# A change to a kernel

A Trainium2 kernel in raw Bass. Each change is traced through the code before it is run; then its result is given, and at the end why.

## The inputs

From the reference program:

~~~python
kernel_name = 'mk_recurrent_d1_jaxref_r8_30087e'
_drawn_inputs = setup_inputs
def setup_inputs(seed: int=0):
    np.random.seed(seed)
    _w = jnp.asarray
    def _L0_attn_setup():
        import jax, jax.numpy as jnp
        import numpy as np
        N_HEAD = 16
        N_EMBD = 128
        HEAD_DIM = N_EMBD // N_HEAD
        ROPE_BASE = 10000.0
        def _rotary_cos_sin(T, dim, dtype=jnp.float32):
            inv_freq = 1.0 / ROPE_BASE ** (jnp.arange(0, dim, 2, dtype=jnp.float32) / dim)
            freqs = jnp.arange(T, dtype=jnp.float32)[:, None] * inv_freq[None, :]
            cos = jnp.cos(freqs).astype(jnp.bfloat16).astype(dtype)
            sin = jnp.sin(freqs).astype(jnp.bfloat16).astype(dtype)
            return (cos[None, :, None, :], sin[None, :, None, :])
        def _apply_rotary(x, cos, sin):
            d = x.shape[3] // 2
            x1, x2 = (x[..., :d], x[..., d:])
            y1 = x1 * cos + x2 * sin
            y2 = -x1 * sin + x2 * cos
            return jnp.concatenate([y1, y2], axis=3).astype(x.dtype)
        key = jax.random.key(seed)
        ks = jax.random.split(key, 8)
        B, T, C = (2, 256, N_EMBD)
        scale = C ** (-0.5)
        x = jax.random.normal(ks[0], (B, T, C), dtype=jnp.float32)
        Wq1 = jax.random.normal(ks[1], (C, C), dtype=jnp.float32) * scale
        Wk1 = jax.random.normal(ks[2], (C, C), dtype=jnp.float32) * scale
        Wq2 = jax.random.normal(ks[3], (C, C), dtype=jnp.float32) * scale
        Wk2 = jax.random.normal(ks[4], (C, C), dtype=jnp.float32) * scale
        Wv = jax.random.normal(ks[5], (C, C), dtype=jnp.float32) * scale
        Wout = jax.random.normal(ks[6], (C, C), dtype=jnp.float32) * scale
        return {'x': x, 'Wq1': Wq1, 'Wk1': Wk1, 'Wq2': Wq2, 'Wk2': Wk2, 'Wv': Wv, 'Wout': Wout}
    _L0_attn_in = _L0_attn_setup()
    def _L0_ffn_setup():
        import jax, jax.numpy as jnp
        import numpy as np
        B, T, D, E, K = (4, 256, 128, 8, 2)
        key = jax.random.key(seed)
        k1, k2, k3 = jax.random.split(key, 3)
        x = jax.random.normal(k1, (B, T, D), dtype=jnp.float32)
        Wg = jax.random.normal(k2, (D, E), dtype=jnp.float32) * (1.0 / np.sqrt(D))
        lim = float(np.sqrt(6.0 / (D + D)))
        We = jax.random.uniform(k3, (E, D, D), dtype=jnp.float32, minval=-lim, maxval=lim)
        return {'x': x, 'Wg': Wg, 'We': We}
    _L0_ffn_in = _L0_ffn_setup()
    _d = {'L0_attn_x': _L0_attn_in['x'], 'L0_attn_Wq1': _L0_attn_in['Wq1'], 'L0_attn_Wk1': _L0_attn_in['Wk1'], 'L0_attn_Wq2': _L0_attn_in['Wq2'], 'L0_attn_Wk2': _L0_attn_in['Wk2'], 'L0_attn_Wv': _L0_attn_in['Wv'], 'L0_attn_Wout': _L0_attn_in['Wout'], 'L0_ffn_Wg': _L0_ffn_in['Wg'], 'L0_ffn_We': _L0_ffn_in['We']}
    _x0 = _d['L0_attn_x']
    _d['L0_attn_x'] = jax.random.normal(jax.random.fold_in(jax.random.key(seed), 1), (8, 512, 128), dtype=_x0.dtype)
    del _x0
    return _d
def setup_inputs(seed=0):
    import zlib
    import numpy as np
    out = dict(_drawn_inputs(seed))
    spreads = {}
    factors = {}
    for name, (base, spread) in spreads.items():
        noise = np.random.default_rng([zlib.crc32(name.encode()), seed]).standard_normal(out[name].shape)
        drawn = base * np.exp(spread * noise) if base else spread * noise
        out[name] = jnp.asarray(drawn.astype(out[name].dtype))
    for name, factor in factors.items():
        out[name] = (out[name] * factor).astype(out[name].dtype)
    return out
~~~

## The kernel

This version passes the check below.

~~~python
from contextlib import ExitStack
import concourse.bass as bass
from concourse import mybir
P = 128
C = 128
H = 16
D = 8
E = 8
T = 512
SUB = 64
NSUB = P // SUB
GH = 32 // D
NG = H // GH
ZF = D * D
BANK = 512
HB = BANK // ZF
EB = BANK // C
NCH = T // P
EPS = 1e-5
TOPK_EPS = 1e-9
ALU = mybir.AluOpType
ACT = mybir.ActivationFunctionType
AX = mybir.AxisListType
F32 = mybir.dt.float32
U32 = mybir.dt.uint32
C_ID = 0
C_CAUSAL = C_ID + P
C_HEAD = C_CAUSAL + SUB
C_IOTA = C_HEAD + GH
C_TRIG = C_IOTA + E
C_POW = C_TRIG + NCH * 2 * D
C_ALL = C_POW + 1
def attention_moe_kernel(nc, x, wq1, wk1, wq2, wk2, wv, wout, wg, we, consts, out):
    B = x.shape[0]
    N = B * NCH
    x_rows = x.rearrange("b (c p) d -> b p c d", p=P)
    out_rows = out.rearrange("b (c p) d -> (b c) p d", p=P)
    with ExitStack() as ctx:
        def sb(name, shape, dt=F32):
            return ctx.enter_context(nc.sbuf_tensor(name, shape, dt))
        def two(name, shape, dt=F32):
            return [sb(f"{name}{i}", shape, dt) for i in range(2)]
        def sem(name):
            return ctx.enter_context(nc.semaphore(name))
        def sem2(name):
            return [sem(f"{name}{i}") for i in range(2)]
        cst = sb("cst", [P, C_ALL])
        w_raw = sb("w_raw", [P, 6, C])
        w_qk = sb("w_qk", [P, 4 * C])
        w_vl = sb("w_vl", [P, C + E])
        w_outT = sb("w_outT", [P, C])
        w_e = sb("w_e", [P, E, C])
        x_sb = sb("x_sb", [P, N, C])
        stats = sb("stats", [P, 6])
        mv = sb("mv", [P, 2])
        vare = sb("vare", [P, 1])
        rstd = sb("rstd", [P, 1])
        xn = two("xn", [P, C])
        xnT = two("xnT", [P, P])
        trig = sb("trig", [P, 2, 4 * C])
        rot = two("rot", [P, 4 * C])
        vl = two("vl", [P, C + E])
        kv = two("kv", [P, H * ZF])
        k2T = two("k2T", [P, P])
        q2T = two("q2T", [P, P])
        q2Th = two("q2Th", [P, GH, P])
        s2m = two("s2m", [P, H, SUB])
        dS = two("dS", [P, NSUB, GH * ZF])
        S_lo = [sb(f"S_lo{c}", [P, GH * ZF]) for c in range(NCH)]
        S_mid = [sb(f"S_mid{c}", [P, GH * ZF]) for c in range(NCH)]
        qZ = sb("qZ", [P, H * ZF])
        y = sb("y", [P, C])
        yT = sb("yT", [P, P])
        wF = sb("wF", [P, E, C])
        f = two("f", [P, C])
        th = two("th", [P, C])
        g = two("g", [P, C])
        sg = two("sg", [P, C])
        res = two("res", [P, C])
        top = sb("top", [P, 8])
        idx = sb("idx", [P, 8], U32)
        idf = sb("idf", [P, 2])
        lm = sb("lm", [P, E])
        eg = sb("eg", [P, E])
        zsum = sb("zsum", [P, 1])
        oh = sb("oh", [P, E])
        oh2 = sb("oh2", [P, E])
        me = sb("me", [P, E])
        msum = sb("msum", [P, 1])
        den = sb("den", [P, 1])
        rden = sb("rden", [P, 1])
        wgt = sb("wgt", [P, E])
        bank01 = ctx.enter_context(nc.psum_tensor("bank01", [P, 2, BANK], F32))
        bank = [bank01[:, 0, :], bank01[:, 1, :]]
        bank += [ctx.enter_context(nc.psum_tensor(f"bank{i}", [P, BANK], F32)) for i in range(2, 8)]
        p_qk = p_tt = bank[0]
        p_vl = bank[1]
        p_ds = bank01[:, :, 0:GH * ZF]
        p_f = [bank[2], bank[3]]
        p_y = bank[2]
        p_out = bank[3]
        p_s2 = [bank[4], bank[5]]
        p_z = [bank[6], bank[7]]
        cst_in, w_in, wge_in = sem("cst_in"), sem("w_in"), sem("wge_in")
        x0_in, x_in = sem("x0_in"), sem("x_in")
        wT_mm, wT_ready = sem("wT_mm"), sem("wT_ready")
        stats_ok, mv_ok, vare_ready = sem("stats_ok"), sem("mv_ok"), sem("vare_ready")
        rstd_ready, xn_ready = sem("rstd_ready"), sem("xn_ready")
        qk_mm, vl_mm, tt_mm, ds_mm = sem("qk_mm"), sem("vl_mm"), sem("tt_mm"), sem("ds_mm")
        f_mm, s2_mm, z_mm = sem2("f_mm"), sem2("s2_mm"), sem2("z_mm")
        s2_first, z_first = sem2("s2_first"), sem2("z_first")
        y_mm, out_mm = sem("y_mm"), sem("out_mm")
        xnT_ready, vl_ready, tt_ready, yT_ready = sem("xnT_ready"), sem("vl_ready"), sem("tt_ready"), sem("yT_ready")
        eg_ready, th_ready = sem("eg_ready"), sem("th_ready")
        trig_ready, rot_ready, kv_ready = sem("trig_ready"), sem("rot_ready"), sem("kv_ready")
        s2m_ready, qZ_ready, wF_ready = sem2("s2m_ready"), sem2("qZ_ready"), sem2("wF_ready")
        dS_ready, mid_ready, lo_ready = sem("dS_ready"), sem("mid_ready"), sem("lo_ready")
        y_ready, f_ready, g_ready = sem("y_ready"), sem("f_ready"), sem("g_ready")
        sg_ready, res_ready = sem("sg_ready"), sem("res_ready")
        top_ok, idx_ok, idf_ok, lm_ready = sem("top_ok"), sem("idx_ok"), sem("idf_ok"), sem("lm_ready")
        oh_ok, oh2_ok, me_ok, den_ok, rden_ok, wgt_ok = (
            sem("oh_ok"), sem("oh2_ok"), sem("me_ok"), sem("den_ok"), sem("rden_ok"), sem("wgt_ok"))
        out_dma = sem2("out_dma")
        ident = cst[:, C_ID:C_ID + P]
        def steps(eng, step):
            for i in range(NCH + 1):
                step(lambda k, i=i: i + k, i % NCH, first=i == 0, last=False)
            with eng.Fori(1, B - 1) as b:
                seen = {}
                def at(k):
                    if k not in seen:
                        seen[k] = eng.snap(b * NCH + k)
                    return seen[k]
                for k in range(-1, NCH + 4):
                    if k >= 0:
                        at(k)
                for i in range(1, NCH + 1):
                    step(lambda k, i=i: at(i + k), i % NCH, first=False, last=False)
            for i in range(N - NCH + 1, N):
                step(lambda k, i=i: i + k, i % NCH, first=False, last=i == N - 1)
        block = ctx.enter_context(nc.Block())
        @block.sync
        def _(sp):
            sp.dma_start(cst[:, :], consts).then_inc(cst_in, 16)
            sp.dma_start(x_sb[:, 0:NCH, :], x_rows[0]).then_inc(x0_in, 16)
            for i, w in enumerate((wq1, wk1, wq2, wk2, wv, wout)):
                sp.dma_start(w_raw[:, i, :], w).then_inc(w_in, 16)
            sp.dma_start(w_vl[:, C:C + E], wg).then_inc(wge_in, 16)
            sp.dma_start(w_e[:, :, :], we.rearrange("e d m -> d e m")).then_inc(wge_in, 16)
            for b in range(1, B):
                sp.dma_start(x_sb[:, b * NCH:(b + 1) * NCH, :], x_rows[b]).then_inc(x_in, 16)
            def store(at, c, first, last):
                sp.wait_ge(res_ready, at(1))
                o = out_rows[at(0)] if first or last or isinstance(at(0), int) else out_rows[bass.ds(at(0), 1)].rearrange("o p d -> (o p) d")
                sp.dma_start(o, res[c % 2][:, :]).then_inc(out_dma[c % 2], 16)
            steps(sp, store)
            for p in range(2):
                sp.wait_ge(out_dma[p], 16 * (N // 2))
        @block.tensor
        def _(pe):
            pe.wait_ge(cst_in, 16)
            pe.wait_ge(w_in, 96)
            for i in range(6):
                dst = bank[i // 4][:, (i % 4) * C:(i % 4 + 1) * C]
                pe.transpose(dst, w_raw[:, i, :], ident).then_inc(wT_mm, 1)
            def transpose_x(at, p):
                pe.wait_ge(xn_ready, at(1))
                return pe.transpose(p_tt[:, 2 * P:3 * P], xn[p][:, :], ident)
            def project(at, c):
                p = c % 2
                pe.wait_ge(xnT_ready, at(1))
                pe.wait_ge(dS_ready, at(0))
                pe.matmul(p_qk[:, :], xnT[p][:, :], w_qk[:, :], start=True, stop=True).then_inc(qk_mm, 1)
                pe.matmul(p_vl[:, 0:C + E], xnT[p][:, :], w_vl[:, :], start=True, stop=True).then_inc(vl_mm, 1)
            def experts(at, c, half):
                if half == 0:
                    pe.wait_ge(yT_ready, at(-1))
                else:
                    pe.wait_ge(sg_ready, at(-1))
                pe.matmul(p_f[half][:, :], xnT[c % 2][:, :], w_e[:, half * EB:(half + 1) * EB, :],
                          start=True, stop=True).then_inc(f_mm[half], 1)
            def transposes(at, c, more):
                p = c % 2
                pe.wait_ge(rot_ready, at(1))
                pe.transpose(p_tt[:, 0:P], rot[p][:, 3 * C:4 * C], ident)
                mm = pe.transpose(p_tt[:, P:2 * P], rot[p][:, 2 * C:3 * C], ident)
                if more:
                    mm = transpose_x(lambda k: at(k + 1), 1 - p)
                mm.then_inc(tt_mm, 1)
            def increments(at, c):
                p = c % 2
                for u in range(NSUB):
                    rows = slice(u * SUB, (u + 1) * SUB)
                    for gr in range(NG):
                        mm = pe.matmul(p_ds[32 * gr:32 * gr + 32, u, :],
                                       rot[p][rows, 3 * C + 32 * gr:3 * C + 32 * gr + 32],
                                       kv[p][rows, gr * GH * ZF:(gr + 1) * GH * ZF],
                                       start=True, stop=True, skip_group_check=True)
                mm.then_inc(ds_mm, 1)
            def scores(at, c, gi, more):
                p = c % 2
                for half in range(2):
                    gr = gi * 2 + half
                    if gr == 0:
                        pe.wait_ge(tt_ready, at(1))
                    if gi == 0:
                        pe.wait_ge(s2m_ready[half], at(0))
                    else:
                        pe.wait_ge(s2_first[half], at(1))
                    if gr == 1:
                        pe.wait_ge(kv_ready, at(1))
                        pe.wait_ge(vl_ready, at(1))
                        if more:
                            pe.wait_ge(xnT_ready, at(2))
                    rows = slice(32 * gr, 32 * gr + 32)
                    for u in range(NSUB):
                        cols = slice(u * SUB, (u + 1) * SUB)
                        mm = pe.matmul(
                            p_s2[half][cols, gi * GH * SUB:(gi + 1) * GH * SUB],
                            k2T[p][rows, cols], q2Th[p][rows, :, cols],
                            start=True, stop=True, skip_group_check=True)
                    mm.then_inc((s2_first if gi == 0 else s2_mm)[half], 1)
            def from_states(at, c):
                p = c % 2
                if c == 0:
                    pe.wait_ge(dS_ready, at(1))
                else:
                    pe.wait_ge(mid_ready, at(1))
                for gi in range(NG // 2):
                    for half in range(2):
                        if gi == 0:
                            pe.wait_ge(qZ_ready[half], at(0))
                        else:
                            pe.wait_ge(z_first[half], at(1))
                        if gi == 1 and half == 1:
                            pe.wait_ge(s2m_ready[0], at(1))
                        gr = gi * 2 + half
                        rows = slice(32 * gr, 32 * gr + 32)
                        for u in range(NSUB):
                            if c == 0 and u == 0:
                                continue
                            cols = slice(u * SUB, (u + 1) * SUB)
                            S = (S_lo[c][:, :] if u == 0 else dS[p][:, 0, :] if c == 0 else S_mid[c][:, :])
                            mm = pe.matmul(p_z[half][cols, gi * GH * ZF:(gi + 1) * GH * ZF],
                                           q2T[p][rows, cols], S[rows, :],
                                           start=(gi == 0), stop=False, skip_group_check=True)
                        if gi == 0:
                            mm.then_inc(z_first[half], 1)
            def from_block(at, c, half):
                p = c % 2
                for slot in range(HB):
                    gi, r = divmod(slot, GH)
                    h = (gi * 2 + half) * GH + r
                    for u in range(NSUB):
                        rows = slice(u * SUB, (u + 1) * SUB)
                        mm = pe.matmul(p_z[half][rows, slot * ZF:(slot + 1) * ZF],
                                       s2m[p][rows, half * HB + slot, :], kv[p][rows, h * ZF:(h + 1) * ZF],
                                       start=(c == 0 and u == 0 and slot == 0), stop=(slot == HB - 1),
                                       skip_group_check=True)
                mm.then_inc(z_mm[half], 1)
            def transpose_y(at, last):
                pe.wait_ge(y_ready, at(1))
                if not last:
                    pe.wait_ge(wF_ready[0], at(2))
                pe.transpose(p_y[:, 0:P], y[:, :], ident).then_inc(y_mm, 1)
            def project_out(at):
                pe.wait_ge(yT_ready, at(1))
                pe.matmul(p_out[:, 0:C], yT[:, :], w_outT[:, :], start=True, stop=True).then_inc(out_mm, 1)
            def now(k):
                return k
            pe.wait_ge(wT_ready, 2)
            pe.wait_ge(wge_in, 32)
            transpose_x(now, 0).then_inc(tt_mm, 1)
            project(now, 0)
            for half in range(2):
                pe.matmul(p_f[half][:, :], xnT[0][:, :], w_e[:, half * EB:(half + 1) * EB, :],
                          start=True, stop=True).then_inc(f_mm[half], 1)
            transposes(now, 0, True)
            scores(now, 0, 0, True)
            increments(now, 0)
            scores(now, 0, 1, True)
            def step(at, c, first, last):
                def nxt(k):
                    return at(k + 1)
                m = (c + 1) % NCH
                if not first:
                    pe.wait_ge(wF_ready[1], at(1))
                    project_out(lambda k: at(k - 1))
                if not last:
                    project(nxt, m)
                from_states(at, c)
                from_block(at, c, 0)
                pe.wait_ge(s2m_ready[1], at(1))
                if not last:
                    more = not (isinstance(at(0), int) and at(0) == N - 2)
                    transposes(nxt, m, more)
                    experts(nxt, m, 0)
                from_block(at, c, 1)
                if not last:
                    scores(nxt, m, 0, more)
                    increments(nxt, m)
                    experts(nxt, m, 1)
                    scores(nxt, m, 1, more)
                transpose_y(at, last)
                if last:
                    pe.wait_ge(wF_ready[1], at(1))
                    project_out(at)
            steps(pe, step)
        @block.scalar
        def _(act):
            act.wait_ge(wT_mm, 4)
            nc.scalar.copy(w_qk[:, :], bank[0][:, :]).then_inc(wT_ready, 1)
            act.wait_ge(wT_mm, 6)
            nc.scalar.copy(w_outT[:, :], bank[1][:, C:2 * C])
            nc.scalar.copy(w_vl[:, 0:C], bank[1][:, 0:C]).then_inc(wT_ready, 1)
            def copy_xT(at, c):
                nc.scalar.copy(xnT[c % 2][:, :], p_tt[:, 2 * P:3 * P]).then_inc(xnT_ready, 1)
            def front(at, c, more):
                p = c % 2
                act.wait_ge(vl_mm, at(1))
                nc.scalar.copy(vl[p][:, :], p_vl[:, 0:C + E]).then_inc(vl_ready, 1)
                act.wait_ge(lm_ready, at(1))
                nc.scalar.activation(eg[:, :], lm[:, :], ACT.Exp, accum_out=zsum[:, :]).then_inc(eg_ready, 1)
                act.wait_ge(tt_mm, at(2))
                nc.scalar.copy(k2T[p][:, :], p_tt[:, 0:P])
                for r in range(GH):
                    nc.scalar.activation(q2Th[p][:, r, :], p_tt[:, P:2 * P], ACT.Copy,
                                         scale=cst[:, C_HEAD + r:C_HEAD + r + 1])
                nc.scalar.copy(q2T[p][:, :], p_tt[:, P:2 * P]).then_inc(tt_ready, 1)
                if more:
                    copy_xT(at, c + 1)
                act.wait_ge(f_ready, at(1))
                nc.scalar.activation(th[p][:, :], f[p][:, :], ACT.Tanh, scale=0.5).then_inc(th_ready, 1)
            act.wait_ge(tt_mm, 1)
            copy_xT(None, 0)
            front(lambda k: k, 0, True)
            def step(at, c, first, last):
                if not last:
                    front(lambda k: at(k + 1), (c + 1) % NCH, not (isinstance(at(0), int) and at(0) == N - 2))
                act.wait_ge(y_mm, at(1))
                if not first:
                    act.wait_ge(out_mm, at(0))
                nc.scalar.mul(yT[:, :], p_y[:, 0:P], 0.5 / (D * D)).then_inc(yT_ready, 1)
            steps(act, step)
        @block.gpsimd
        def _(pool):
            def front(at, c, first=False):
                p = c % 2
                pool.wait_ge(trig_ready, at(1))
                tr = trig[:, :, :].rearrange("p s (n a j) -> p s n a j", a=2, j=D // 2)
                ro = rot[p][:, :].rearrange("p (n a j) -> p n a j", a=2, j=D // 2)
                nc.gpsimd.tensor_tensor(ro[:, :, 0, :], tr[:, 0, :, 0, :], tr[:, 1, :, 1, :], ALU.add)
                nc.gpsimd.tensor_tensor(ro[:, :, 1, :], tr[:, 0, :, 1, :], tr[:, 1, :, 0, :],
                                        ALU.subtract).then_inc(rot_ready, 1)
                pool.wait_ge(rot_ready, at(1))
                pool.wait_ge(vl_ready, at(1))
                k1 = rot[p][:, C:2 * C].rearrange("p (h i) -> p h i", h=H)
                v = vl[p][:, 0:C].rearrange("p (h d) -> p h d", h=H)
                nc.gpsimd.tensor_tensor(
                    kv[p][:, :].rearrange("p (h i d) -> p h i d", h=H, i=D),
                    k1.unsqueeze(3).to_broadcast([P, H, D, D]),
                    v.unsqueeze(2).to_broadcast([P, H, D, D]), ALU.mult).then_inc(kv_ready, 1)
                pool.wait_ge(dS_ready, at(1))
                if c == 0:
                    nc.gpsimd.tensor_tensor(S_lo[1][:, :], dS[p][:, 0, :], dS[p][:, 1, :],
                                            ALU.add).then_inc(mid_ready, 1)
                else:
                    add = nc.gpsimd.tensor_tensor(S_mid[c][:, :], S_lo[c][:, :], dS[p][:, 0, :], ALU.add)
                    add.then_inc(mid_ready, 1)
                    if c < NCH - 1:
                        pool.wait_ge(mid_ready, at(1))
                        nc.gpsimd.tensor_tensor(S_lo[c + 1][:, :], S_mid[c][:, :], dS[p][:, 1, :], ALU.add)
            def finish(at, c):
                p = c % 2
                pool.wait_ge(sg_ready, at(1))
                if not isinstance(at(0), int) or at(0) >= 2:
                    pool.wait_ge(out_dma[p], stored(at, c))
                n = at(0)
                xs = x_sb[:, n, :] if isinstance(n, int) else x_sb[:, bass.ds(n, 1), :].rearrange("p o d -> p (o d)")
                nc.gpsimd.tensor_tensor(res[p][:, :], sg[p][:, :], xs, ALU.add).then_inc(res_ready, 1)
            def root(at):
                pool.wait_ge(vare_ready, at(1))
                nc.gpsimd.tensor_tensor(rstd[:, :], vare[:, :], cst[:, C_POW:C_POW + 1],
                                        ALU.pow).then_inc(rstd_ready, 1)
            def stored(at, c):
                n = at(0)
                if isinstance(n, int):
                    return 16 * (n // 2)
                return pool.snap((n - c % 2) * 8)
            pool.wait_ge(cst_in, 16)
            root(lambda k: k)
            root(lambda k: k + 1)
            front(lambda k: k, 0)
            def step(at, c, first, last):
                p = c % 2
                if not (isinstance(at(0), int) and at(0) >= N - 2):
                    root(lambda k: at(k + 2))
                if not last:
                    front(lambda k: at(k + 1), (c + 1) % NCH)
                if not first:
                    finish(lambda k: at(k - 1), (c - 1) % NCH)
                if last:
                    finish(at, c)
            steps(pool, step)
        @block.vector
        def _(dve):
            def x_of(at):
                n = at(0)
                return x_sb[:, n, :] if isinstance(n, int) else x_sb[:, bass.ds(n, 1), :].rearrange("p o d -> p (o d)")
            def moments(at):
                xs = x_of(at)
                nc.vector.bn_stats(stats[:, :], xs).then_inc(stats_ok, 1)
            def variance(at):
                nc.vector.bn_aggr(mv[:, :], stats[:, :]).then_inc(mv_ok, 1)
                dve.wait_ge(mv_ok, at(1))
                nc.vector.tensor_scalar(vare[:, :], mv[:, 1:2], EPS, None, ALU.add).then_inc(vare_ready, 1)
            def normalise(at, c):
                p = c % 2
                xs = x_of(at)
                dve.wait_ge(rstd_ready, at(1))
                nc.vector.tensor_scalar(xn[p][:, :], xs, mv[:, 0:1], rstd[:, 0:1], ALU.subtract,
                                        ALU.mult).then_inc(xn_ready, 1)
            def rotate(at, c, first=False):
                dve.wait_ge(qk_mm, at(1))
                if not first:
                    dve.wait_ge(rot_ready, at(0))
                tab = cst[:, C_TRIG + c * 2 * D:C_TRIG + (c + 1) * 2 * D].rearrange("p (s i) -> p s i", s=2)
                NI = 4 * H
                qk = p_qk[:, :].rearrange("p (n i) -> p n i", i=D)
                nc.vector.tensor_tensor(trig[:, :, :].rearrange("p s (n i) -> p s n i", i=D),
                                        qk.unsqueeze(1).to_broadcast([P, 2, NI, D]),
                                        tab.unsqueeze(2).to_broadcast([P, 2, NI, D]),
                                        ALU.mult).then_inc(trig_ready, 1)
            def gate(at, c):
                lg = vl[c % 2][:, C:C + E]
                nc.vector.max(top[:, :], lg).then_inc(top_ok, 1)
                dve.wait_ge(top_ok, at(1))
                nc.vector.tensor_scalar(lm[:, :], lg, top[:, 0:1], None, ALU.subtract).then_inc(lm_ready, 1)
                nc.vector.max_index(idx[:, :], top[:, :], lg).then_inc(idx_ok, 1)
                dve.wait_ge(idx_ok, at(1))
                nc.vector.tensor_copy(idf[:, :], idx[:, 0:2]).then_inc(idf_ok, 1)
                dve.wait_ge(idf_ok, at(1))
                iota = cst[:, C_IOTA:C_IOTA + E]
                nc.vector.tensor_scalar(oh[:, :], iota, idf[:, 0:1], None, ALU.is_equal).then_inc(oh_ok, 1)
                dve.wait_ge(oh_ok, at(1))
                nc.vector.scalar_tensor_tensor(oh2[:, :], iota, idf[:, 1:2], oh[:, :], ALU.is_equal,
                                               ALU.add).then_inc(oh2_ok, 1)
                dve.wait_ge(oh2_ok, at(1))
                dve.wait_ge(eg_ready, at(1))
                nc.vector.tensor_tensor_reduce(out=me[:, :], in0=oh2[:, :], in1=eg[:, :], scale=1.0,
                                               scalar=0.0, op0=ALU.mult, op1=ALU.add,
                                               accum_out=msum[:, :]).then_inc(me_ok, 1)
                dve.wait_ge(me_ok, at(1))
                nc.vector.scalar_tensor_tensor(den[:, :], zsum[:, :], TOPK_EPS, msum[:, :], ALU.mult,
                                               ALU.add).then_inc(den_ok, 1)
                dve.wait_ge(den_ok, at(1))
                nc.vector.reciprocal(rden[:, :], den[:, :]).then_inc(rden_ok, 1)
                dve.wait_ge(rden_ok, at(1))
                nc.vector.tensor_scalar(wgt[:, :], me[:, :], rden[:, 0:1], None, ALU.mult).then_inc(wgt_ok, 1)
                dve.wait_ge(wgt_ok, at(1))
            def weigh(at, half):
                dve.wait_ge(f_mm[half], at(1))
                es = slice(half * EB, (half + 1) * EB)
                nc.vector.tensor_tensor(wF[:, es, :], p_f[half][:, :].rearrange("p (e m) -> p e m", e=EB),
                                        wgt[:, es].unsqueeze(2).to_broadcast([P, EB, C]),
                                        ALU.mult).then_inc(wF_ready[half], 1)
            def sum_experts(at, c):
                for half in range(2):
                    dve.wait_ge(wF_ready[half], at(1))
                nc.vector.tensor_reduce(f[c % 2][:, :], wF[:, :, :].rearrange("p e m -> p m e"), AX.X,
                                        ALU.add).then_inc(f_ready, 1)
            def mask_state(at, c, first=False):
                p = c % 2
                dve.wait_ge(ds_mm, at(1))
                if not first:
                    dve.wait_ge(mid_ready, at(0))
                hm = cst[:, C_HEAD:C_HEAD + GH]
                nc.vector.tensor_tensor(
                    dS[p][:, :, :].rearrange("p u (r z) -> p u r z", r=GH),
                    p_ds.rearrange("p u (r z) -> p u r z", r=GH),
                    hm.unsqueeze(1).unsqueeze(3).to_broadcast([P, NSUB, GH, ZF]),
                    ALU.mult).then_inc(dS_ready, 1)
            def mask_scores(at, c):
                p = c % 2
                for half in range(2):
                    dve.wait_ge(s2_mm[half], at(1))
                    nc.vector.tensor_tensor(
                        s2m[p][:, half * HB:(half + 1) * HB, :],
                        p_s2[half][:, :].rearrange("p (h t) -> p h t", h=HB),
                        cst[:, C_CAUSAL:C_CAUSAL + SUB].unsqueeze(1).to_broadcast([P, HB, SUB]),
                        ALU.mult).then_inc(s2m_ready[half], 1)
            def times_q1(at, c, half):
                dve.wait_ge(z_mm[half], at(1))
                q1 = rot[c % 2][:, 0:C].rearrange("p (gi a ri) -> p gi a ri", a=2, ri=GH * D)
                nc.vector.tensor_tensor(
                    qZ[:, :].rearrange("p (gi a ri d) -> p gi a ri d", a=2, ri=GH * D, d=D)[:, :, half],
                    p_z[half][:, :].rearrange("p (gi ri d) -> p gi ri d", ri=GH * D, d=D),
                    q1[:, :, half, :].unsqueeze(3).to_broadcast([P, NG // 2, GH * D, D]),
                    ALU.mult).then_inc(qZ_ready[half], 1)
            def sum_y(at, first):
                for half in range(2):
                    dve.wait_ge(qZ_ready[half], at(1))
                if not first:
                    dve.wait_ge(y_mm, at(0))
                nc.vector.tensor_reduce(y[:, :].rearrange("p (h d) -> p h d", h=H),
                                        qZ[:, :].rearrange("p (h i d) -> p h d i", h=H, i=D), AX.X,
                                        ALU.add).then_inc(y_ready, 1)
            def silu(at, c):
                dve.wait_ge(th_ready, at(1))
                nc.vector.scalar_tensor_tensor(g[c % 2][:, :], th[c % 2][:, :], 1.0, f[c % 2][:, :],
                                               ALU.add, ALU.mult).then_inc(g_ready, 1)
            def gate_out(at, c):
                dve.wait_ge(out_mm, at(1))
                dve.wait_ge(g_ready, at(1))
                if isinstance(at(0), int) and at(0) >= 2:
                    dve.wait_ge(res_ready, at(-1))
                nc.vector.tensor_tensor(sg[c % 2][:, :], p_out[:, 0:C], g[c % 2][:, :],
                                        ALU.mult).then_inc(sg_ready, 1)
            def now(k):
                return k
            dve.wait_ge(x0_in, 16)
            dve.wait_ge(cst_in, 16)
            moments(now)
            dve.wait_ge(stats_ok, 1)
            variance(now)
            normalise(now, 0)
            moments(lambda k: k + 1)
            dve.wait_ge(stats_ok, 2)
            variance(lambda k: k + 1)
            normalise(lambda k: k + 1, 1)
            rotate(now, 0, True)
            dve.wait_ge(vl_ready, 1)
            gate(now, 0)
            weigh(now, 0)
            weigh(now, 1)
            sum_experts(now, 0)
            mask_scores(now, 0)
            mask_state(now, 0, True)
            dve.wait_ge(x_in, 16 * (B - 1))
            def step(at, c, first, last):
                def nxt(k):
                    return at(k + 1)
                m = (c + 1) % NCH
                more = not (isinstance(at(0), int) and at(0) >= N - 2)
                if more:
                    moments(lambda k: at(k + 2))
                    dve.wait_ge(stats_ok, at(3))
                silu(at, c)
                if more:
                    variance(lambda k: at(k + 2))
                if not last:
                    rotate(nxt, m)
                if not last:
                    dve.wait_ge(vl_ready, at(2))
                if not first:
                    gate_out(lambda k: at(k - 1), (c - 1) % NCH)
                if not last:
                    gate(nxt, m)
                if more:
                    dve.wait_ge(tt_mm, at(1))
                    normalise(lambda k: at(k + 2), c % 2)
                times_q1(at, c, 0)
                if not last:
                    weigh(nxt, 0)
                times_q1(at, c, 1)
                sum_y(at, first)
                if not last:
                    weigh(nxt, 1)
                    sum_experts(nxt, m)
                    mask_scores(nxt, m)
                    mask_state(nxt, m)
                if last:
                    gate_out(at, c)
            steps(dve, step)
_INS = ["L0_attn_x", "L0_attn_Wq1", "L0_attn_Wk1", "L0_attn_Wq2", "L0_attn_Wk2", "L0_attn_Wv", "L0_attn_Wout",
        "L0_ffn_Wg", "L0_ffn_We"]
def shape_constants():
    import ml_dtypes
    import numpy as np
    k = np.zeros((P, C_ALL), np.float32)
    p = np.arange(P)
    k[:, C_ID:C_ID + P] = np.eye(P)
    k[:, C_CAUSAL:C_CAUSAL + SUB] = np.arange(SUB)[None, :] >= (p % SUB)[:, None]
    k[:, C_HEAD:C_HEAD + GH] = (p // D % GH)[:, None] == np.arange(GH)[None, :]
    k[:, C_POW] = -0.5
    k[:, C_IOTA:C_IOTA + E] = np.arange(E)
    inv = (np.float32(1.0) / np.float32(10000.0) ** (np.arange(0, D, 2, dtype=np.float32) / np.float32(D)))
    ang = np.arange(T, dtype=np.float32)[:, None] * inv[None, :].astype(np.float32)
    for s, fn in enumerate((np.cos, np.sin)):
        tab = fn(ang.astype(np.float32)).astype(ml_dtypes.bfloat16).astype(np.float32)
        tab = np.concatenate([tab, tab], axis=1).reshape(NCH, P, D)
        for c in range(NCH):
            a = C_TRIG + c * 2 * D + s * D
            k[:, a:a + D] = tab[c]
    return k
def kernel(**inputs):
    import numpy as np
    import concourse.bacc as bacc
    from concourse import mybir as mb
    from concourse.bass_utils import run_bass_kernel_spmd
    nc = bacc.Bacc("TRN2", target_bir_lowering=False, num_devices=1)
    arrays, args = {}, []
    for name in _INS:
        a = np.ascontiguousarray(inputs[name])
        arrays[f"in_{name}"] = a
        args.append(nc.dram_tensor(f"in_{name}", a.shape, mb.dt.from_np(a.dtype), kind="ExternalInput").ap())
    k = shape_constants()
    arrays["shape_consts"] = k
    args.append(nc.dram_tensor("shape_consts", k.shape, mb.dt.from_np(k.dtype), kind="ExternalInput").ap())
    shape = inputs["L0_attn_x"].shape
    args.append(nc.dram_tensor("out_0", shape, mb.dt.float32, kind="ExternalOutput").ap())
    attention_moe_kernel(nc, *args)
    r = run_bass_kernel_spmd(nc, [arrays], core_ids=[0])
    return r.results[0]["out_0"]
~~~

## The check

Each version is built for the chip and then run in the instruction-level simulator with its race detector on. The run must end, and the outputs must be finite and agree with the reference within bounds. A version can fail by a data race, a semaphore race, a deadlock, NaN or inf, wrong values, a read of memory that it has not written, or a refusal by the build. The simulator fills memory that was never written with NaN and refuses most reads of bytes that still belong to an earlier tile.

## Change 1, to the kernel above

~~~diff
--- before.py
+++ after.py
@@ -174,9 +174,11 @@
                 pe.matmul(p_vl[:, 0:C + E], xnT[p][:, :], w_vl[:, :], start=True, stop=True).then_inc(vl_mm, 1)
             def experts(at, c, half):
                 if half == 0:
-                    pe.wait_ge(yT_ready, at(-1))
+                    if not (isinstance(at(0), int) and at(0) < 2):
+                        pe.wait_ge(yT_ready, at(-1))
                 else:
-                    pe.wait_ge(sg_ready, at(-1))
+                    if not (isinstance(at(0), int) and at(0) < 3):
+                        pe.wait_ge(sg_ready, at(-2))
                 pe.matmul(p_f[half][:, :], xnT[c % 2][:, :], w_e[:, half * EB:(half + 1) * EB, :],
                           start=True, stop=True).then_inc(f_mm[half], 1)
             def transposes(at, c, more):
@@ -263,7 +265,11 @@
                 if not last:
                     pe.wait_ge(wF_ready[0], at(2))
                 pe.transpose(p_y[:, 0:P], y[:, :], ident).then_inc(y_mm, 1)
-            def project_out(at):
+            def project_out(at, last):
+                if not last:
+                    pe.wait_ge(wF_ready[1], at(3))
+                elif isinstance(at(0), int) and at(0) == N - 1:
+                    pe.wait_ge(sg_ready, at(0))
                 pe.wait_ge(yT_ready, at(1))
                 pe.matmul(p_out[:, 0:C], yT[:, :], w_outT[:, :], start=True, stop=True).then_inc(out_mm, 1)
             def now(k):
@@ -283,28 +289,26 @@
                 def nxt(k):
                     return at(k + 1)
                 m = (c + 1) % NCH
-                if not first:
-                    pe.wait_ge(wF_ready[1], at(1))
-                    project_out(lambda k: at(k - 1))
+                more = not (isinstance(at(0), int) and at(0) >= N - 2)
                 if not last:
                     project(nxt, m)
+                    experts(nxt, m, 0)
+                    experts(nxt, m, 1)
                 from_states(at, c)
+                if not last:
+                    transposes(nxt, m, more)
                 from_block(at, c, 0)
                 pe.wait_ge(s2m_ready[1], at(1))
-                if not last:
-                    more = not (isinstance(at(0), int) and at(0) == N - 2)
-                    transposes(nxt, m, more)
-                    experts(nxt, m, 0)
+                if not first:
+                    project_out(lambda k: at(k - 1), last)
                 from_block(at, c, 1)
                 if not last:
                     scores(nxt, m, 0, more)
                     increments(nxt, m)
-                    experts(nxt, m, 1)
                     scores(nxt, m, 1, more)
                 transpose_y(at, last)
                 if last:
-                    pe.wait_ge(wF_ready[1], at(1))
-                    project_out(at)
+                    project_out(at, last)
             steps(pe, step)
         @block.scalar
         def _(act):
@@ -344,7 +348,7 @@
             steps(act, step)
         @block.gpsimd
         def _(pool):
-            def front(at, c, first=False):
+            def front(at, c, more):
                 p = c % 2
                 pool.wait_ge(trig_ready, at(1))
                 tr = trig[:, :, :].rearrange("p s (n a j) -> p s n a j", a=2, j=D // 2)
@@ -352,6 +356,8 @@
                 nc.gpsimd.tensor_tensor(ro[:, :, 0, :], tr[:, 0, :, 0, :], tr[:, 1, :, 1, :], ALU.add)
                 nc.gpsimd.tensor_tensor(ro[:, :, 1, :], tr[:, 0, :, 1, :], tr[:, 1, :, 0, :],
                                         ALU.subtract).then_inc(rot_ready, 1)
+                if more:
+                    root(lambda k: at(k + 1))
                 pool.wait_ge(rot_ready, at(1))
                 pool.wait_ge(vl_ready, at(1))
                 k1 = rot[p][:, C:2 * C].rearrange("p (h i) -> p h i", h=H)
@@ -389,14 +395,11 @@
                 return pool.snap((n - c % 2) * 8)
             pool.wait_ge(cst_in, 16)
             root(lambda k: k)
-            root(lambda k: k + 1)
-            front(lambda k: k, 0)
+            front(lambda k: k, 0, True)
             def step(at, c, first, last):
                 p = c % 2
-                if not (isinstance(at(0), int) and at(0) >= N - 2):
-                    root(lambda k: at(k + 2))
-                if not last:
-                    front(lambda k: at(k + 1), (c + 1) % NCH)
+                if not last:
+                    front(lambda k: at(k + 1), (c + 1) % NCH, not (isinstance(at(0), int) and at(0) >= N - 2))
                 if not first:
                     finish(lambda k: at(k - 1), (c - 1) % NCH)
                 if last:
@@ -527,8 +530,8 @@
             moments(lambda k: k + 1)
             dve.wait_ge(stats_ok, 2)
             variance(lambda k: k + 1)
+            rotate(now, 0, True)
             normalise(lambda k: k + 1, 1)
-            rotate(now, 0, True)
             dve.wait_ge(vl_ready, 1)
             gate(now, 0)
             weigh(now, 0)
@@ -545,38 +548,40 @@
                 if more:
                     moments(lambda k: at(k + 2))
                     dve.wait_ge(stats_ok, at(3))
-                silu(at, c)
+                if not last:
+                    rotate(nxt, m)
                 if more:
                     variance(lambda k: at(k + 2))
                 if not last:
-                    rotate(nxt, m)
-                if not last:
                     dve.wait_ge(vl_ready, at(2))
-                if not first:
-                    gate_out(lambda k: at(k - 1), (c - 1) % NCH)
+                silu(at, c)
                 if not last:
                     gate(nxt, m)
+                    weigh(nxt, 0)
+                    weigh(nxt, 1)
                 if more:
                     dve.wait_ge(tt_mm, at(1))
                     normalise(lambda k: at(k + 2), c % 2)
                 times_q1(at, c, 0)
-                if not last:
-                    weigh(nxt, 0)
+                if not first:
+                    gate_out(lambda k: at(k - 1), (c - 1) % NCH)
+                if not last:
+                    sum_experts(nxt, m)
                 times_q1(at, c, 1)
                 sum_y(at, first)
                 if not last:
-                    weigh(nxt, 1)
-                    sum_experts(nxt, m)
+                    mask_state(nxt, m)
                     mask_scores(nxt, m)
-                    mask_state(nxt, m)
                 if last:
                     gate_out(at, c)
             steps(dve, step)
 _INS = ["L0_attn_x", "L0_attn_Wq1", "L0_attn_Wk1", "L0_attn_Wq2", "L0_attn_Wk2", "L0_attn_Wv", "L0_attn_Wout",
         "L0_ffn_Wg", "L0_ffn_We"]
 def shape_constants():
-    import ml_dtypes
     import numpy as np
+    def to_bf16(a):
+        u = a.astype(np.float32).view(np.uint32)
+        return ((u + 0x7FFF + ((u >> 16) & 1)) & np.uint32(0xFFFF0000)).view(np.float32)
     k = np.zeros((P, C_ALL), np.float32)
     p = np.arange(P)
     k[:, C_ID:C_ID + P] = np.eye(P)
@@ -585,9 +590,9 @@
     k[:, C_POW] = -0.5
     k[:, C_IOTA:C_IOTA + E] = np.arange(E)
     inv = (np.float32(1.0) / np.float32(10000.0) ** (np.arange(0, D, 2, dtype=np.float32) / np.float32(D)))
-    ang = np.arange(T, dtype=np.float32)[:, None] * inv[None, :].astype(np.float32)
+    ang = np.arange(T, dtype=np.float32)[:, None] * inv[None, :]
     for s, fn in enumerate((np.cos, np.sin)):
-        tab = fn(ang.astype(np.float32)).astype(ml_dtypes.bfloat16).astype(np.float32)
+        tab = to_bf16(fn(ang))
         tab = np.concatenate([tab, tab], axis=1).reshape(NCH, P, D)
         for c in range(NCH):
             a = C_TRIG + c * 2 * D + s * D
~~~

### Trace

1. The hunks, in diff order.
- PE `experts`: half 0 (bank 2) skips the `yT_ready` wait for blocks below 2. Half 1 (bank 3) waits on `sg_ready` at(-2), skipped below 3.
- PE `project_out` gains `last`, a `wF_ready[1]` wait at at(3), and one `sg_ready` wait.
- PE `step`: both experts move up behind `project`, `transposes` moves ahead of `from_block(…, 0)`, and `project_out` moves behind it.
- Pool: `root` moves inside `front`, after the rotation.
- DVE prologue: `rotate` precedes `normalise(1)`.
- DVE `step`: `rotate`, `silu`, `weigh`, `gate_out`, `sum_experts`, and `mask_state`/`mask_scores` are reordered.
- Host: bf16 rounding is done by hand.

2. Bank 2 (`p_f[0]` and `p_y`). In step i, `experts(nxt, m, 0)` waits `yT_ready >= i`, the copy of y block i-1, which was the bank's last reader after `transpose_y(i-1)`. That transpose had itself waited `wF_ready[0] >= i+1`. With i=1 the wait is 1; with i=N-2 it is N-2.
Does the skip at i=0 leave `weigh(0,0)` unordered? `project(nxt, m)` just before waits `dS_ready >= 1`. On DVE that increment comes from `mask_state(now, 0, True)`, after `sum_experts(now, 0)`, which waited both `wF_ready`. The read is finished. Later in step i, `transpose_y` waits `wF_ready[0]` at(2) = i+2, which covers `weigh(i+1,0)`.

3. Bank 3 (`p_f[1]` and `p_out`). In step i-1 the order is experts(i,1), then project_out(i-2), read by gate_out(i-2), which brings `sg_ready` to i-1. In step i, `pe.wait_ge(sg_ready, at(-2))` is i+1-2 = i-1, an exact match.
- i=0: covered by `dS_ready >= 1`, as in step 2.
- i=1: block 2 is skipped, and step 0 issued no project_out. The last reader is weigh(1,1). `project` waits `dS_ready >= 2`, and mask_state(1) follows sum_experts(1) on DVE.
- i=2: sg_ready 1 is gate_out(0), in DVE step 1.

Inside the loop the instance test is false, so the wait always runs; the loop's first block is 5, so no negative count arises.

4. `project_out(lambda k: at(k - 1), last)`: at(3) is i+2, meaning weigh(i+1,1), the last reader of the expert data in bank 3. At i=1 that is 3, reached in DVE step 1.
In the last step, the first call has at(0) = N-2 and takes neither branch. Is gate_out(N-3)'s read of bank 3 ordered before this write? PE has just passed `pe.wait_ge(s2m_ready[1], at(1))` = N, from mask_scores(N-1) at the end of DVE step N-2. gate_out(N-3) is earlier in that step, and its `sg_ready` was consumed nowhere on DVE. The Trainium skill calls the VectorE queue strict FIFO, and an increment of a later instruction follows the earlier ones. The mask also depends, through `mid_ready`, on Pool. The read is over.
The second call has at(0) = N-1 and waits `sg_ready >= N-1`, gate_out(N-2), issued on DVE before the second `times_q1`.

5. Can the PE order deadlock in a middle step i? project(i+1) needs xnT_ready i+2 and dS_ready i+1, both from step i-1. The experts need yT_ready i and sg_ready i-1, likewise past. from_states needs mid_ready i+1 (dS_ready i+1 when c == 0), qZ_ready i and s2m_ready[0] i+1, all fed by DVE step i-1.
Then transposes(i+1) needs rot_ready i+2 and, through `transpose_x`, xn_ready i+3. DVE step i reaches `normalise` after rotate(i+1) (qk_mm i+2, issued), variance, vl_ready i+2, silu (th_ready i+1, from ACT step i-1), gate (eg_ready i+2, ACT ahead of its tt_mm wait), and weigh (f_mm i+2 on both halves, issued before the transposes). It then needs tt_mm i+1 and rstd_ready i+3.
Pool gives that in `front` after rot(i+1), whose vare_ready i+3 comes from DVE's variance, already issued. No edge returns to a later PE instruction.

6. The rest of the step. times_q1(i,0) needs from_block(i,0), which precedes project_out on PE. project_out(i-1) needs wF_ready[1] i+2, issued on DVE before times_q1. gate_out(i-1) needs out_mm i, which then follows. times_q1(i,1) needs from_block(i,1), next on PE. mask_state needs increments(i+1), whose waits are tt_ready, kv_ready, vl_ready and xnT_ready, supplied by ACT and Pool. mask_scores needs the second scores, which wait only `s2_first`. transpose_y needs sum_y, issued before both masks. The chain closes.

7. Prologue. DVE `rotate(now, 0, True)` needs qk_mm 1, from xn_ready 1. Pool: root(0), rot(0), then root(1) on vare_ready 2, already sent. normalise(1) then gives xn_ready 2, which PE needs in its first transposes. No cycle. variance(1) overwrites `vare` only after normalise(0) waited `rstd_ready` 1, so root(0) had read it. root(1) overwrites `rstd` only after vare_ready 2, issued behind normalise(0).

8. Bank 0 with the earlier transposes: qk(i+1) is read by rotate(i+1), and rot_ready i+2 implies it. The old `p_ds` was read before dS_ready i+1. ACT's copies of p_tt finish before increments(i+1): `tt_ready` at(1) and `xnT_ready` at(2) are waited in `scores`. Bank 1 is guarded by `vl_ready`, waited there too.

9. SBUF reuse. copy_xT(i+2) writes `xnT[i % 2]`, last read by project(i) and experts(i, both) in PE step i-1, so tt_mm i+3 covers them. `k2T` and `q2T` of block i-1 are past. `g[i % 2]` written by silu(i) was last read by gate_out(i-2) in DVE step i-1; gate_out(i-1) reads the other slot. `f[(i+1) % 2]` was last read by silu(i-1) and by tanh, whose `th_ready` silu waited.
Symbolic gate_out(i-1) omits `res_ready`: is sg free? rotate(i+1) waits `rot_ready` i+1, and Pool's rot(i) follows finish(i-3) on Pool. An instruction completes for all eight cores, each taking its share in order, so finish(i-3) is over.
dS, kv and trig keep `mid_ready` at(0), the PE order and `rot_ready`.

10. Same-engine dependences. The Trainium skill says VectorE's drain does not make a read-after-write safe. Each new adjacency has a wait: `wgt_ok` in gate before weigh, `wF_ready` in sum_experts, `mv_ok` in variance before normalise, `g_ready` in gate_out, `stats_ok` before bn_aggr. On Pool, `rot` is still re-read behind `rot_ready`, with root in between.

11. Counts. `root` runs for 0, 1, then i+2 up to N-1, since `more` is false from N-2; DVE's variances match. PE's `more` gives tt_mm N+1 at the end, the value ACT waits. Loop indices run from at(0) to at(7), and all are snapped.

12. Host: `u + 0x7FFF + ((u >> 16) & 1)` masked to the high half is round-to-nearest-even bf16 for finite values, uint32 without overflow for values within ±1. `inv` is already float32, so `fn(ang)` is float32.

13. Weighing: no fault was found. The riskiest new access is experts(i+1,1) overwriting bank 3 early in the step; it is closed by `pe.wait_ge(sg_ready, at(-2))`, and for blocks 1 and 2 by project's `dS_ready` wait. The forecast is a pass.

Verdict before the run: it passes the check (chance of passing: 88 in 100).

### Result

The version passed the check.

## Why change 1 passed

A near version deadlocked:

~~~text
DeadlockException: Deadlock detected!
simulate(): machine quiescent with 24 timeline(s) still parked — deadlock:
  core 0 I-1272: parked on SemWait { wait: SyncWait { sync_type: semaphore, id: 114, ant_name: Some("tt_mm"), wait_mode: sem_ge_imm, wait_value: Some(4), wait_reg: None }, receive_overhead_ns: 8 }
  core 0 I-1498: parked on SemWait { wait: SyncWait { sync_type: semaphore, id: 143, ant_name: Some("dS_ready"), wait_mode: sem_ge_imm, wait_value: Some(3), wait_reg: None }, receive_overhead_ns: 35 }
[cut]
~~~

From that version to this one:

~~~diff
--- before.py
+++ after.py
@@ -175,7 +175,9 @@
             def experts(at, c, half):
                 if half == 0:
-                    pe.wait_ge(yT_ready, at(-1))
+                    if not (isinstance(at(0), int) and at(0) < 2):
+                        pe.wait_ge(yT_ready, at(-1))
                 else:
-                    pe.wait_ge(sg_ready, at(-1))
+                    if not (isinstance(at(0), int) and at(0) < 3):
+                        pe.wait_ge(sg_ready, at(-2))
                 pe.matmul(p_f[half][:, :], xnT[c % 2][:, :], w_e[:, half * EB:(half + 1) * EB, :],
                           start=True, stop=True).then_inc(f_mm[half], 1)
~~~

The easiest place to break is the second expert matmul, now issued at the start of PE step i ahead of `project_out`. It must not overwrite bank 3 before `gate_out` has read it, nor wait for a gate whose input PE has yet to issue. `pe.wait_ge(sg_ready, at(-2))`, called with `nxt`, asks for i-1, which is `gate_out(i-2)`, the bank's last gate reader, fed by the previous step's `project_out`.

The near version's `pe.wait_ge(sg_ready, at(-1))` asks for i. At i=1 that is `gate_out(0)`, which waits for `out_mm` 1 from `project_out(0)`, later on PE in the same step: a cycle. PE stops before `transposes(2)`. `tt_mm` has then reached 3 (prologue, blocks 0 and 1), so `I-1272`, parked on 4, is likely ACT's `front` for block 2. `I-1498`, on `dS_ready` 3, is likely Pool's `front` for block 2, since DVE is held in `weigh` for the missing matmul. The printed lines do not include the `sg_ready` wait; the list is cut.

The skips lose no ordering: they drop only waits for 0 or less. The deciding rule comes from the code: a wait must not need a later instruction of its own queue.

The trace in hindsight. The forecast was right. Step 3 decided it: it derived i-1 and matched it to `gate_out(i-2)`. Step 6 put `out_mm` i after the matmul, which is why i would not do. Recounted: the `sg_ready` and `yT_ready` values, `tt_mm` ending at N+1, and snapped indices 0 to 7. No step that the verdict rests on is false, but some remarks are inexact. In step 4, `mid_ready` is waited in `mask_state`, not in `mask_scores`, and it orders nothing about `gate_out`. Step 6's list of waits, which `scores` carries ahead of `increments`, leaves out `s2m_ready`, met in the step before. Step 11 credits `more` with the final `tt_mm`, but each `transposes` call increments it once whatever `more` is. The run settles the doubts about bank 3 in the last step (4), the queue cycles (5 to 7), and reuse of `sg` without a `res_ready` wait (9), for the checker only; a chip was not run.

To carry over. When an instruction is moved ahead of another on the same queue, recompute the waits it carries: each count must be reachable from work already issued, and the waits it carries, or those passed before it, must still cover the last reader of the bank it overwrites.
